# A change to a kernel

A Trainium2 kernel in Tile. Each change is traced through the code before it is run; then its result is given, and at the end why.

## The reference

~~~python
import numpy as np
import jax
import jax.numpy as jnp
def _softmax(x, axis=-1):
    return jax.nn.softmax(x, axis=axis)
def _gelu(x):
    return jax.nn.gelu(x, approximate=True)
def _silu(x):
    return jax.nn.silu(x)
def _sigmoid(x):
    return jax.nn.sigmoid(x)
def _layernorm(x, axis=-1, eps=1e-05):
    m = jnp.mean(x, axis=axis, keepdims=True)
    v = jnp.var(x, axis=axis, keepdims=True)
    return (x - m) / jnp.sqrt(v + eps)
def _scatter_add(tgt, idx, src, axis=0):
    return tgt.at[idx].add(src)
def _segment_sum(src, seg, n):
    return jax.ops.segment_sum(src, seg, n)
kernel_name = 'mk_xattn_seq_d1_seqx_r4_bc1146'
def setup_inputs(seed: int=0):
    np.random.seed(seed)
    _w = jnp.asarray
    def _rec_inputs():
        import jax
        import jax.numpy as jnp
        _rk = jax.random.key(seed)
        x = -0.0003929 + 0.9999 * jax.random.normal(jax.random.fold_in(_rk, 1), (32, 112, 512), jnp.float32)
        _lenS = 112 - jax.random.randint(jax.random.fold_in(_rk, 7), (32,), 0, max(1, 112 // 4) + 1, jnp.int32)
        _lenS2 = 375 - jax.random.randint(jax.random.fold_in(_rk, 8), (32,), 0, max(1, 375 // 4) + 1, jnp.int32)
        _ctx_2048P = jax.random.normal(jax.random.fold_in(_rk, 11), (32, 16, 512), jnp.float32)
        _ctx_2048c = jax.random.dirichlet(jax.random.fold_in(_rk, 511), 0.3 * jnp.ones((16,), jnp.float32), (32, 375))
        _ctx_2048t = jnp.einsum('bsk,bkd->bsd', _ctx_2048c, _ctx_2048P)
        _ctx_2048t = _ctx_2048t * jax.lax.rsqrt(jnp.mean(jnp.square(_ctx_2048t)) + 1e-12) * 0.953939
        ctx_2048 = -8.57375e-05 + 0.999917 * (_ctx_2048t + 0.3 * jax.random.normal(jax.random.fold_in(_rk, 611), (32, 375, 512), jnp.float32))
        _validS = jnp.arange(112)[None, :] < _lenS[:, None]
        _validS2 = jnp.arange(375)[None, :] < _lenS2[:, None]
        _causal = jnp.tril(jnp.ones((112, 112), dtype=bool))
        mask_BxS2_bf1 = jnp.ones((32, 375), dtype=bool)
        return (x, ctx_2048, mask_BxS2_bf1)
    x, ctx_2048, mask_BxS2_bf1 = _rec_inputs()
    def _L0_xattn_setup():
        import jax, jax.numpy as jnp
        import numpy as np
        HIDDEN = 512
        HEADS = 16
        HEAD_DIM = HIDDEN // HEADS
        LN_EPS = 1e-05
        GATE_INIT = 0.5
        def _layer_norm(x, gamma, beta):
            mu = jnp.mean(x, axis=-1, keepdims=True)
            var = jnp.mean(jnp.square(x - mu), axis=-1, keepdims=True)
            return (x - mu) * jax.lax.rsqrt(var + LN_EPS) * gamma + beta
        key = jax.random.key(seed)
        ks = jax.random.split(key, 8)
        B, T_TEXT, T_AUDIO = (4, 512, 375)
        s = 0.02
        return {'hidden_states': jax.random.normal(ks[0], (B, T_TEXT, HIDDEN), jnp.float32), 'audio_kv': jax.random.normal(ks[1], (B, T_AUDIO, HIDDEN), jnp.float32), 'audio_attention_mask': jnp.ones((B, T_AUDIO), dtype=bool), 'Wq': jax.random.normal(ks[2], (HIDDEN, HIDDEN), jnp.float32) * s, 'Wk': jax.random.normal(ks[3], (HIDDEN, HIDDEN), jnp.float32) * s, 'Wv': jax.random.normal(ks[4], (HIDDEN, HIDDEN), jnp.float32) * s, 'Wo': jax.random.normal(ks[5], (HIDDEN, HIDDEN), jnp.float32) * s, 'ln_gamma': jnp.ones((HIDDEN,), jnp.float32), 'ln_beta': jnp.zeros((HIDDEN,), jnp.float32), 'gate': jnp.array([GATE_INIT], jnp.float32)}
    _L0_xattn_all = _L0_xattn_setup()
    _L0_xattn_in = {k: v for k, v in _L0_xattn_all.items() if k in ('Wq', 'Wk', 'Wv', 'Wo', 'ln_gamma', 'ln_beta', 'gate')}
    del _L0_xattn_all
    return {'x': x, 'ctx_2048': ctx_2048, 'mask_BxS2_bf1': mask_BxS2_bf1, 'L0_xattn_Wq': _L0_xattn_in['Wq'], 'L0_xattn_Wk': _L0_xattn_in['Wk'], 'L0_xattn_Wv': _L0_xattn_in['Wv'], 'L0_xattn_Wo': _L0_xattn_in['Wo'], 'L0_xattn_ln_gamma': _L0_xattn_in['ln_gamma'], 'L0_xattn_ln_beta': _L0_xattn_in['ln_beta'], 'L0_xattn_gate': _L0_xattn_in['gate']}
def reference(x, ctx_2048, mask_BxS2_bf1, L0_xattn_Wq, L0_xattn_Wk, L0_xattn_Wv, L0_xattn_Wo, L0_xattn_ln_gamma, L0_xattn_ln_beta, L0_xattn_gate):
    import jax
    import jax.numpy as jnp
    def _L0_xattn_ref(hidden_states, audio_kv, audio_attention_mask, Wq, Wk, Wv, Wo, ln_gamma, ln_beta, gate):
        import jax, jax.numpy as jnp
        import numpy as np
        HIDDEN = 512
        HEADS = 16
        HEAD_DIM = HIDDEN // HEADS
        LN_EPS = 1e-05
        GATE_INIT = 0.5
        def _layer_norm(x, gamma, beta):
            mu = jnp.mean(x, axis=-1, keepdims=True)
            var = jnp.mean(jnp.square(x - mu), axis=-1, keepdims=True)
            return (x - mu) * jax.lax.rsqrt(var + LN_EPS) * gamma + beta
        B, Tt, D = hidden_states.shape
        Ta = audio_kv.shape[1]
        scale = HEAD_DIM ** (-0.5)
        a = _layer_norm(audio_kv, ln_gamma, ln_beta)
        Q = (hidden_states @ Wq.T).reshape(B, Tt, HEADS, HEAD_DIM).transpose(0, 2, 1, 3)
        K = (a @ Wk.T).reshape(B, Ta, HEADS, HEAD_DIM).transpose(0, 2, 1, 3)
        V = (a @ Wv.T).reshape(B, Ta, HEADS, HEAD_DIM).transpose(0, 2, 1, 3)
        scores = jnp.einsum('bhtd,bhsd->bhts', Q, K) * scale
        mask = audio_attention_mask[:, None, None, :]
        scores = jnp.where(mask, scores, jnp.float32(-jnp.inf))
        attn = jax.nn.softmax(scores, axis=-1)
        out = jnp.einsum('bhts,bhsd->bhtd', attn, V)
        out = out.transpose(0, 2, 1, 3).reshape(B, Tt, D)
        out = out @ Wo.T
        return hidden_states + jnp.tanh(gate) * out
    x = _L0_xattn_ref(x, ctx_2048, mask_BxS2_bf1, L0_xattn_Wq, L0_xattn_Wk, L0_xattn_Wv, L0_xattn_Wo, L0_xattn_ln_gamma, L0_xattn_ln_beta, L0_xattn_gate)
    return x
_drawn_inputs = setup_inputs
def setup_inputs(seed=0):
    import zlib
    import numpy as np
    out = dict(_drawn_inputs(seed))
    spreads = {'L0_xattn_ln_gamma': (1.0, 0.6), 'L0_xattn_ln_beta': (0.0, 0.8)}
    factors = {'L0_xattn_Wq': 8.0, 'L0_xattn_Wk': 8.0}
    for name, (base, spread) in spreads.items():
        noise = np.random.default_rng([zlib.crc32(name.encode()), seed]).standard_normal(out[name].shape)
        drawn = base * np.exp(spread * noise) if base else spread * noise
        out[name] = jnp.asarray(drawn.astype(out[name].dtype))
    for name, factor in factors.items():
        out[name] = (out[name] * factor).astype(out[name].dtype)
    return out
~~~

## The kernel

This version passes the check below.

~~~python
import math
from contextlib import ExitStack
import concourse.bass as bass
import concourse.tile as tile
from concourse import mybir
from concourse.masks import make_identity
from concourse._compat import with_exitstack
F32 = mybir.dt.float32
F32R = mybir.dt.float32r
F16 = mybir.dt.float16
U32 = mybir.dt.uint32
AF = mybir.ActivationFunctionType
ALU = mybir.AluOpType
AX = mybir.AxisListType
PSUM = bass.MemoryType.PSUM
G = 4
H = 16
HD = 32
KT = 4
NC3 = 3
CP = 125
CW = 126
NS = NC3 * CW
KP = NS + 2
VP = 2 * HD + 2
BIG = 32768.0
EXP_MASK = 0x7F800000
LOG_TOP = 12.0 * math.log(2.0)
EPS = 1e-5
@with_exitstack
def xattn_kernel(
    ctx: ExitStack,
    tc: tile.TileContext,
    x: bass.AP,
    cx: bass.AP,
    mask: bass.AP,
    wq: bass.AP,
    wk: bass.AP,
    wv: bass.AP,
    wo: bass.AP,
    gamma: bass.AP,
    beta: bass.AP,
    gate: bass.AP,
    out: bass.AP,
):
    nc = tc.nc
    B, NQ, D = x.shape
    NG = B // G
    GQ = G * NQ
    AW = GQ + 16
    ctx.enter_context(tc.manual_schedule())
    keep = ctx.enter_context(tc.tile_pool(name="keep", bufs=1))
    ps_pj = ctx.enter_context(tc.tile_pool(name="ps_pj", bufs=3, space=PSUM))
    ps_qk = ctx.enter_context(tc.tile_pool(name="ps_qk", bufs=2, space=PSUM))
    ps_mx = ctx.enter_context(tc.tile_pool(name="ps_mx", bufs=2, space=PSUM))
    ps_av = ctx.enter_context(tc.tile_pool(name="ps_av", bufs=1, space=PSUM))
    def kt(shape, dt, name):
        return keep.tile(shape, dt, name=name, tag=name)
    seq = [0]
    def nm(s):
        seq[0] += 1
        return f"{s}_{seq[0]}"
    def bank():
        return ps_pj.tile([128, 512], F32, name=nm("pj"), tag="pj")
    ident = kt([128, 128], F32, "ident")
    make_identity(nc, ident)
    wT = {}
    for w in "kvqo":
        wT[w] = (kt([128, KT, D], F32R, f"w{w}h"), kt([128, KT, D], F32R, f"w{w}l"))
    bk = kt([128, KT], F32, "bk")
    bv = kt([128, KT], F32, "bv")
    qmx = kt([128, 1], F32, "qmx")
    tg = kt([128, 1], F32, "tg")
    mbias = kt([128, NC3, B], F32, "mbias")
    mrow = kt([B, KP], F16, "mrow")
    kst = [kt([100, H, KP], F16, f"kst{i}") for i in range(2)]
    qst = [kt([100, H, NQ], F16, f"qst{i}") for i in range(3)]
    vct = [kt([128, NC3, H, VP], F16, f"vct{i}") for i in range(2)]
    aTh = kt([128, KT, NC3, CW], F32R, "aTh")
    aTl = kt([128, KT, NC3, CW], F32R, "aTl")
    khi = kt([128, KT, KP], F16, "khi")
    klo = kt([128, KT, KP], F16, "klo")
    NAT = 6
    ath = [kt([128, AW], F16, f"ath{i}") for i in range(NAT)]
    atl = [kt([128, AW], F16, f"atl{i}") for i in range(NAT)]
    x_pool = ctx.enter_context(tc.tile_pool(name="x_pool", bufs=1))
    cx_pool = ctx.enter_context(tc.tile_pool(name="cx_pool", bufs=2))
    def load_ctx(b):
        t = cx_pool.tile([128, NC3, D], F32, name=nm("cx"), tag="cx")
        src = cx[b].rearrange("(p c) f -> p c f", c=NC3)
        nc.sync.dma_start(out=t[0:112], in_=src[0:112])
        nc.sync.dma_start(out=t[112:CP], in_=src[112:CP])
        return t
    st = {}
    st["cx", 0] = load_ctx(0)
    with tc.tile_pool(name="prep", bufs=1) as prep:
        gb = prep.tile([128, D], F32, name="gb")
        bb = prep.tile([128, D], F32, name="bb")
        nat = {w: prep.tile([128, KT, D], F32, name=f"nat_{w}") for w in "kv"}
        nat["q"] = nat["k"]
        nat["o"] = nat["v"]
        tmp = prep.tile([128, KT, D], F32, name="wtmp")
        def load_perm(t, w):
            for j in range(4):
                nc.sync.dma_start(
                    out=t[32 * j : 32 * j + 32],
                    in_=w[128 * j : 128 * j + 128].rearrange("(m d) i -> d m i", d=HD),
                )
        def load_nat(t, w):
            nc.sync.dma_start(out=t, in_=w.rearrange("(m p) i -> p m i", p=128))
        load_perm(nat["k"], wk)
        nc.sync.dma_start(out=gb, in_=gamma.partition_broadcast(128))
        nc.sync.dma_start(out=bb, in_=beta.partition_broadcast(128))
        load_nat(nat["v"], wv)
        mk = prep.tile([B, CP * NC3], mybir.dt.uint8, name="mk")
        nc.sync.dma_start(out=mk, in_=mask)
        gt = prep.tile([128, 1], F32, name="gt")
        nc.sync.dma_start(out=gt, in_=gate.partition_broadcast(128))
        for t in kst:
            nc.gpsimd.memset(t[96:100], 1.0)
            nc.gpsimd.memset(t[96:98], BIG)
        for t in qst:
            nc.gpsimd.memset(t[96:100], BIG)
        for t in vct:
            nc.gpsimd.memset(t[:, :, :, HD : HD + 1], 1.0)
        nc.gpsimd.memset(aTh[:, :, :, CP:CW].bitcast(F32), 0.0)
        nc.gpsimd.memset(aTl[:, :, :, CP:CW].bitcast(F32), 0.0)
        nc.gpsimd.memset(khi[:, :, NS:KP], 0.0)
        nc.gpsimd.memset(klo[:, :, NS:KP], 0.0)
        for t in ath + atl:
            nc.gpsimd.memset(t[:, GQ:AW], 0.0)
        nc.scalar.activation(tg, gt, AF.Tanh)
        def scales(w, bias):
            mx = prep.tile([128, KT], F32, name=f"mx_{w}")
            ab = prep.tile([128, KT], F32, name=f"ab_{w}")
            p2 = prep.tile([128, KT], F32, name=f"p2_{w}")
            up = prep.tile([128, KT], F32, name=f"up_{w}")
            dn = prep.tile([128, KT], F32, name=f"dn_{w}")
            n = nat[w]
            nc.vector.tensor_tensor(tmp, n, bb.unsqueeze(1).broadcast_to([128, KT, D]), op=ALU.mult)
            nc.vector.tensor_reduce(out=bias, in_=tmp, axis=AX.X, op=ALU.add)
            nc.vector.tensor_tensor(n, n, gb.unsqueeze(1).broadcast_to([128, KT, D]), op=ALU.mult)
            nc.vector.tensor_reduce(out=mx, in_=n, axis=AX.X, op=ALU.max, apply_absolute_value=True)
            nc.vector.tensor_scalar(out=ab, in0=bias, scalar1=-1.0, scalar2=None, op0=ALU.mult)
            nc.vector.tensor_tensor(ab, ab, bias, op=ALU.max)
            nc.vector.scalar_tensor_tensor(out=mx, in0=mx, scalar=float(D), in1=ab, op0=ALU.mult, op1=ALU.add)
            nc.vector.tensor_scalar(out=mx, in0=mx, scalar1=1e-30, scalar2=None, op0=ALU.max)
            nc.vector.tensor_scalar(
                out=p2.bitcast(U32), in0=mx.bitcast(U32), scalar1=EXP_MASK, scalar2=None, op0=ALU.bitwise_and
            )
            nc.vector.reciprocal(up, p2)
            nc.vector.tensor_scalar(out=up, in0=up, scalar1=1024.0, scalar2=None, op0=ALU.mult)
            nc.vector.tensor_scalar(out=dn, in0=p2, scalar1=1.0 / 1024.0, scalar2=None, op0=ALU.mult)
            nc.vector.tensor_tensor(bias, bias, up, op=ALU.mult)
            for m in range(KT):
                nc.vector.tensor_scalar(out=n[:, m], in0=n[:, m], scalar1=up[:, m : m + 1], scalar2=None, op0=ALU.mult)
            return dn
        def transposed(w, rows=None):
            hi, lo = wT[w]
            for k in range(KT):
                p = bank()
                for m in range(KT):
                    nc.tensor.transpose(
                        p[:, 128 * m : 128 * m + 128], nat[w][:, m, 128 * k : 128 * k + 128], ident
                    )
                if rows is None:
                    nc.scalar.copy(hi[:, k], p)
                    nc.vector.tensor_tensor(lo[:, k], p, hi[:, k], op=ALU.subtract)
                else:
                    s = rows[:, k : k + 1]
                    nc.scalar.activation(hi[:, k], p, AF.Copy, scale=s)
                    nc.vector.scalar_tensor_tensor(
                        out=lo[:, k], in0=p, scalar=s, in1=hi[:, k], op0=ALU.mult, op1=ALU.subtract
                    )
        dk = scales("k", bk)
        transposed("k")
        load_perm(nat["q"], wq)
        dv = scales("v", bv)
        transposed("v")
        load_nat(nat["o"], wo)
        for m in range(KT):
            nc.vector.tensor_scalar(
                out=nat["q"][:, m], in0=nat["q"][:, m], scalar1=dk[:, m : m + 1], scalar2=None, op0=ALU.mult
            )
        transposed("q")
        def spread_max(dst, col):
            p = bank()
            n = col.shape[0]
            nc.tensor.matmul(p[:, :n], col.broadcast_to([n, 128]), ident[:n, :n], start=True, stop=True)
            nc.vector.tensor_reduce(out=dst, in_=p[:, :n], axis=AX.X, op=ALU.max)
        qm = prep.tile([128, 1], F32, name="qm")
        nc.vector.tensor_reduce(out=qm, in_=nat["q"], axis=AX.XY, op=ALU.max, apply_absolute_value=True)
        spread_max(qmx, qm)
        nc.vector.tensor_scalar(out=qmx, in0=qmx, scalar1=float(D), scalar2=None, op0=ALU.mult)
        mf = prep.tile([B, NC3, CW], F32, name="mf")
        nc.vector.memset(mf, 0.0)
        nc.vector.tensor_copy(mf[:, :, 0:CP], mk.rearrange("b (p c) -> b c p", c=NC3))
        nc.vector.memset(mrow, 0.0)
        nc.vector.tensor_scalar(
            out=mrow[:, 0:NS].rearrange("b (c p) -> b c p", c=NC3),
            in0=mf,
            scalar1=BIG,
            scalar2=-BIG,
            op0=ALU.mult,
            op1=ALU.add,
        )
        p = bank()
        for c in range(NC3):
            nc.tensor.transpose(p[:CW, c * B : c * B + B], mf[:, c], ident[:B, :B])
        nc.vector.tensor_scalar(
            out=mbias[:CW],
            in0=p[:CW, : NC3 * B].rearrange("p (c b) -> p c b", c=NC3),
            scalar1=1e30,
            scalar2=-1e30,
            op0=ALU.mult,
            op1=ALU.add,
        )
        nc.vector.tensor_scalar(out=mbias[:CW], in0=mbias[:CW], scalar1=LOG_TOP, scalar2=None, op0=ALU.add)
        transposed("o", rows=dv)
    q_pool = ctx.enter_context(tc.tile_pool(name="q_pool", bufs=2))
    xt_pool = ctx.enter_context(tc.tile_pool(name="xt_pool", bufs=1))
    w_pool = ctx.enter_context(tc.tile_pool(name="w_pool", bufs=2))
    e_pool = ctx.enter_context(tc.tile_pool(name="e_pool", bufs=2))
    o_pool = ctx.enter_context(tc.tile_pool(name="o_pool", bufs=1))
    def split3(p, lhs, rhs, n=None):
        pairs = ((0, 0), (0, 1), (1, 0))
        fns = []
        for i, (a, b) in enumerate(pairs):
            for k in range(KT):
                first, last = i == 0 and k == 0, i == 2 and k == KT - 1
                fns.append((lhs(a, k), rhs(b, k), first, last))
        for l, r, f, s in fns:
            nc.tensor.matmul(p, l, r, start=f, stop=s)
    def ln_stats(b):
        t = st["cx", b]
        s6 = w_pool.tile([128, NC3, 6], F32, name=nm("s6"), tag="s6")
        mv = w_pool.tile([128, NC3, 2], F32, name=nm("mv"), tag="mv")
        rs = w_pool.tile([128, NC3], F32, name=nm("rs"), tag="rs")
        ve = w_pool.tile([128, NC3], F32, name=nm("ve"), tag="ve")
        for c in range(NC3):
            nc.vector.bn_stats(out=s6[:CP, c], in_=t[:CP, c])
            nc.vector.bn_aggr(out=mv[:CP, c], in_=s6[:CP, c])
        nc.gpsimd.tensor_scalar(out=ve[:CP], in0=mv[:CP, :, 1], scalar1=EPS, scalar2=None, op0=ALU.add)
        nc.gpsimd.tensor_tensor(rs[:CP], ve[:CP], mhalf[:CP], op=ALU.pow)
        st["ln", b] = (mv, rs)
    def ln_apply(b):
        t = st["cx", b]
        mv, rs = st["ln", b]
        for c in range(NC3):
            nc.vector.tensor_scalar(
                out=t[:CP, c],
                in0=t[:CP, c],
                scalar1=mv[:CP, c, 0:1],
                scalar2=rs[:CP, c : c + 1],
                op0=ALU.subtract,
                op1=ALU.mult,
            )
    mhalf = kt([128, NC3], F32, "mhalf")
    nc.gpsimd.memset(mhalf, -0.5)
    def t_chunk(b, c):
        t = st["cx", b]
        p = bank()
        for k in range(KT):
            nc.tensor.transpose(p[:, 128 * k : 128 * k + CP], t[:CP, c, 128 * k : 128 * k + 128], ident[:CP, :CP])
        pv = p.rearrange("p (k s) -> p k s", k=KT)[:, :, 0:CP]
        nc.scalar.copy(aTh[:, :, c, 0:CP], pv)
        nc.vector.tensor_tensor(aTl[:, :, c, 0:CP], pv, aTh[:, :, c, 0:CP], op=ALU.subtract)
    def k_proj(b, m):
        p = bank()
        a = (aTh, aTl)
        split3(
            p[:, :NS],
            lambda i, k: wT["k"][i][:, k, 128 * m : 128 * m + 128],
            lambda i, k: a[i][:, k].rearrange("p c s -> p (c s)"),
        )
        nc.scalar.activation(khi[:, m, 0:NS], p[:, :NS], AF.Identity, bias=bk[:, m : m + 1])
        nc.vector.scalar_tensor_tensor(
            out=klo[:, m, 0:NS], in0=p[:, :NS], scalar=bk[:, m : m + 1], in1=khi[:, m, 0:NS], op0=ALU.add, op1=ALU.subtract
        )
    def k_stack(b):
        t = kst[b % 2]
        nc.sync.dma_start(out=t[96:97], in_=mrow[b : b + 1].unsqueeze(1).broadcast_to([1, H, KP]))
        for r, s in ((0, khi), (64, khi), (32, klo)):
            for j in range(4):
                nc.sync.dma_start(out=t[r : r + 32, 4 * j : 4 * j + 4], in_=s[32 * j : 32 * j + 32])
    def v_proj(b, c):
        p = bank()
        a = (aTh, aTl)
        split3(
            p[:CP],
            lambda i, k: a[i][:, k, c, 0:CP],
            lambda i, k: wT["v"][i][:, k],
        )
        v = vct[b % 2]
        pv = p[:CP].rearrange("p (h d) -> p h d", h=H)
        nc.scalar.copy(v[:CP, c, :, 0:HD], pv)
        nc.vector.tensor_tensor(v[:CP, c, :, HD + 1 : VP - 1], pv, v[:CP, c, :, 0:HD], op=ALU.subtract)
    def q_load(g):
        t = x_pool.tile([128, G, D], F32, name=nm("x"), tag="x")
        nc.sync.dma_start(out=t[:NQ], in_=x[G * g : G * g + G].rearrange("b q f -> q b f"))
        st["x", g] = t
    def q_scale(g):
        t = st["x", g]
        ax = w_pool.tile([128, 1], F32, name=nm("ax"), tag="ax")
        d = q_pool.tile([128, 1], F32, name=nm("d"), tag="d")
        sc = q_pool.tile([128, 1], F32, name=nm("sc"), tag="sc", bufs=3)
        nc.vector.tensor_reduce(out=ax[:NQ], in_=t[:NQ], axis=AX.XY, op=ALU.max, apply_absolute_value=True)
        spread_max(d, ax[:NQ])
        nc.vector.tensor_scalar(out=d, in0=d, scalar1=qmx, scalar2=1e-30, op0=ALU.mult, op1=ALU.max)
        nc.vector.tensor_scalar(
            out=sc.bitcast(U32), in0=d.bitcast(U32), scalar1=EXP_MASK, scalar2=None, op0=ALU.bitwise_and
        )
        nc.vector.reciprocal(d, sc)
        nc.vector.tensor_scalar(out=d, in0=d, scalar1=1024.0, scalar2=None, op0=ALU.mult)
        nc.vector.tensor_scalar(
            out=sc, in0=sc, scalar1=1.0 / (1024.0 * math.sqrt(HD)), scalar2=None, op0=ALU.mult
        )
        st["d", g] = d
        st["sc", g] = sc
        st["xT", g] = tuple(xt_pool.tile([128, KT, GQ], F32R, name=nm("xT"), tag=f"xT{i}") for i in range(2))
        st["q", g] = tuple(q_pool.tile([128, G, KT, NQ], F16, name=nm("q"), tag=f"q{i}") for i in range(2))
    def q_trans(g, k):
        t = st["x", g]
        hi, lo = st["xT", g]
        p = bank()
        for i in range(G):
            nc.tensor.transpose(
                p[:, NQ * i : NQ * i + NQ], t[:NQ, i, 128 * k : 128 * k + 128], ident[:NQ, :NQ]
            )
        nc.scalar.copy(hi[:, k], p[:, :GQ])
        nc.vector.tensor_tensor(lo[:, k], p[:, :GQ], hi[:, k], op=ALU.subtract)
    def q_proj(g, m):
        p = bank()
        xT = st["xT", g]
        split3(
            p[:, :GQ],
            lambda i, k: wT["q"][i][:, k, 128 * m : 128 * m + 128],
            lambda i, k: xT[i][:, k],
        )
        hi, lo = st["q", g]
        d = st["d", g]
        pv = p[:, :GQ].rearrange("p (b q) -> p b q", b=G)
        nc.scalar.activation(hi[:, :, m], pv, AF.Copy, scale=d)
        nc.vector.scalar_tensor_tensor(
            out=lo[:, :, m], in0=pv, scalar=d, in1=hi[:, :, m], op0=ALU.mult, op1=ALU.subtract
        )
    def q_stack(b):
        g, i = divmod(b, G)
        hi, lo = st["q", g]
        t = qst[b % 3]
        for r, s in ((0, hi), (32, hi), (64, lo)):
            for j in range(4):
                nc.sync.dma_start(out=t[r : r + 32, 4 * j : 4 * j + 4], in_=s[32 * j : 32 * j + 32, i])
    def max_head(b, h):
        if h == 0:
            st["M", b] = w_pool.tile([128, H], F32, name=nm("M"), tag="M")
        p = ps_mx.tile([128, 512], F32, name=nm("mx"), tag="mx")
        nc.tensor.matmul(p[:NQ, :NS], qst[b % 3][:97, h], kst[b % 2][:97, h, 0:NS], start=True, stop=True)
        nc.vector.tensor_reduce(out=st["M", b][:NQ, h : h + 1], in_=p[:NQ, :NS], axis=AX.X, op=ALU.max)
    def max_rows(b):
        p = bank()
        nc.tensor.transpose(p[:H, :NQ], st["M", b][:NQ], ident[:NQ, :NQ])
        mm = w_pool.tile([H, 2, NQ], F16, name=nm("mm"), tag="mm")
        nc.vector.tensor_scalar(out=mm[:, 0], in0=p[:H, :NQ], scalar1=-1.0 / BIG, scalar2=None, op0=ALU.mult)
        nc.vector.scalar_tensor_tensor(
            out=mm[:, 1], in0=mm[:, 0], scalar=-BIG, in1=p[:H, :NQ], op0=ALU.mult, op1=ALU.subtract
        )
        t = qst[b % 3]
        for r in range(2):
            nc.sync.dma_start(out=t[97 + r : 98 + r], in_=mm[:, r])
    def at_slot(b, g, c):
        return (3 * (4 * b + g) + c) % NAT
    def qk(b, g, c):
        p = ps_qk.tile([128, 512], F32, name=nm("qk"), tag="qk")
        k, q = kst[b % 2], qst[b % 3]
        for i in range(4):
            h = 4 * g + i
            nc.tensor.matmul(
                p[:, NQ * i : NQ * i + NQ], k[:99, h, CW * c : CW * c + 128], q[:99, h], start=True, stop=True
            )
        s = at_slot(b, g, c)
        e = e_pool.tile([128, GQ], F32, name=nm("e"), tag="e")
        sc = st["sc", b // G][:CP]
        bi = mbias[:CP, c, b : b + 1]
        nc.scalar.activation(e[:CP], p[:CP, :GQ], AF.Exp, bias=bi, scale=sc)
        nc.scalar.activation(ath[s][:CP, :GQ], p[:CP, :GQ], AF.Exp, bias=bi, scale=sc)
        nc.gpsimd.tensor_tensor(atl[s][:CP, :GQ], e[:CP], ath[s][:CP, :GQ], op=ALU.subtract)
    def av(b, g):
        if g == 0:
            st["o", b] = o_pool.tile([128, H, HD], F32, name=nm("o"), tag="o", bufs=2)
        p = ps_av.tile([128, 4, VP], F32, name=nm("av"), tag="av")
        v = vct[b % 2]
        for i in range(4):
            h = 4 * g + i
            for c in range(NC3):
                s = at_slot(b, g, c)
                nc.tensor.matmul(
                    p[:, i, 0 : VP - 1], ath[s][:CP, NQ * i : NQ * i + 128], v[:CP, c, h, 0 : VP - 1],
                    start=c == 0, stop=False, skip_group_check=True,
                )
            for c in range(NC3):
                s = at_slot(b, g, c)
                nc.tensor.matmul(
                    p[:, i, 0 : HD + 1], atl[s][:CP, NQ * i : NQ * i + 128], v[:CP, c, h, 0 : HD + 1],
                    start=False, stop=c == 2, skip_group_check=True,
                )
        t = w_pool.tile([128, 4, HD], F32, name=nm("t"), tag="t")
        u = w_pool.tile([128, 4, HD], F32, name=nm("u"), tag="u")
        r = w_pool.tile([128, 4, 1], F32, name=nm("r"), tag="r")
        nc.scalar.copy(t[:NQ], p[:NQ, :, HD + 1 : VP - 1])
        nc.vector.reciprocal(r[:NQ], p[:NQ, :, HD : HD + 1])
        nc.vector.tensor_tensor(u[:NQ], p[:NQ, :, 0:HD], t[:NQ], op=ALU.add)
        nc.vector.tensor_tensor(
            st["o", b][:NQ, 4 * g : 4 * g + 4], u[:NQ], r[:NQ].broadcast_to([NQ, 4, HD]), op=ALU.mult
        )
    def o_trans(b):
        xf = w_pool.tile([128, D], F32, name=nm("xf"), tag="xf")
        nc.sync.dma_start(out=xf[:NQ], in_=x[b])
        st["xf", b] = xf
        p = bank()
        o = st["o", b].rearrange("p h d -> p (h d)")
        for k in range(KT):
            nc.tensor.transpose(p[:, NQ * k : NQ * k + NQ], o[:NQ, 128 * k : 128 * k + 128], ident[:NQ, :NQ])
        oT = tuple(o_pool.tile([128, KT, NQ], F32R, name=nm("oT"), tag=f"oT{i}") for i in range(2))
        st["oT", b] = oT
        for k in range(KT):
            pk = p[:, NQ * k : NQ * k + NQ]
            nc.scalar.activation(oT[0][:, k], pk, AF.Identity, bias=bv[:, k : k + 1])
            nc.vector.scalar_tensor_tensor(
                out=oT[1][:, k], in0=pk, scalar=bv[:, k : k + 1], in1=oT[0][:, k], op0=ALU.add, op1=ALU.subtract
            )
    def o_proj(b):
        p = bank()
        oT = st["oT", b]
        split3(p[:NQ], lambda i, k: oT[i][:, k], lambda i, k: wT["o"][i][:, k])
        xf = st["xf", b]
        nc.vector.scalar_tensor_tensor(
            out=xf[:NQ], in0=p[:NQ], scalar=tg[:NQ], in1=xf[:NQ], op0=ALU.mult, op1=ALU.add
        )
        nc.sync.dma_start(out=out[b], in_=xf[:NQ])
    q_load(0)
    if B > 1:
        st["cx", 1] = load_ctx(1)
    ln_stats(0)
    ln_apply(0)
    for c in range(NC3):
        t_chunk(0, c)
    q_scale(0)
    for k in range(KT):
        q_trans(0, k)
    for m in range(KT):
        q_proj(0, m)
    if NG > 1:
        q_load(1)
    q_stack(0)
    for t in range(B + 2):
        units = []
        def put(pos, fn, *a):
            units.append((pos, len(units), fn, a))
        pos = 0.0
        if t < B:
            for m in range(KT):
                put(pos, k_proj, t, m)
                pos += 1.92
            put(pos - 0.01, k_stack, t)
            if t:
                put(1.0, q_stack, t)
            for c in range(NC3):
                put(pos, v_proj, t, c)
                pos += 2.6
                if t + 1 < B:
                    put(pos, t_chunk, t + 1, c)
                    pos += 0.45
            for h in range(H):
                put(11.0 + h * 0.68, max_head, t, h)
            put(22.4, max_rows, t)
            if t + 1 < B:
                put(0.5, ln_stats, t + 1)
                put(3.0, ln_apply, t + 1)
                pass
            if t + 2 < B:
                put(17.2, lambda b: st.__setitem__(("cx", b), load_ctx(b)), t + 2)
            g, r = divmod(t, G)
            g += 1
            if g < NG:
                if r == 0:
                    put(16.9, q_scale, g)
                    for k in range(KT):
                        put(17.0 + 0.01 * k, q_trans, g, k)
                if r == 1 and g + 1 < NG:
                    put(17.0, q_load, g + 1)
                put(20.3, q_proj, g, r)
        if 0 <= t - 2 < B:
            put(17.0, o_trans, t - 2)
            put(17.6, o_proj, t - 2)
        if 0 <= t - 1 < B:
            b = t - 1
            seqs = []
            for g in range(4):
                for c in range(NC3):
                    seqs.append((qk, b, g, c))
                    if g and c == 1:
                        seqs.append((av, b, g - 1))
            for i, s in enumerate(seqs):
                put(3.2 + i * (19.0 / len(seqs)), *s)
            put(22.3, av, b, 3)
        units.sort(key=lambda u: (u[0], u[1]))
        for _, _, fn, a in units:
            fn(*a)
_INS = (
    "x",
    "ctx_2048",
    "mask_BxS2_bf1",
    "L0_xattn_Wq",
    "L0_xattn_Wk",
    "L0_xattn_Wv",
    "L0_xattn_Wo",
    "L0_xattn_ln_gamma",
    "L0_xattn_ln_beta",
    "L0_xattn_gate",
)
def kernel(**inputs):
    import numpy as _np
    import concourse.bacc as _bacc
    from concourse.bass_utils import run_bass_kernel_spmd as _run
    nc = _bacc.Bacc("TRN2", target_bir_lowering=False, num_devices=1)
    arrays, args = {}, []
    for name in _INS:
        a = _np.ascontiguousarray(inputs[name])
        if a.dtype == _np.bool_:
            a = a.view(_np.uint8)
        arrays[f"in_{name}_dram"] = a
        args.append(nc.dram_tensor(f"in_{name}_dram", a.shape, mybir.dt.from_np(a.dtype), kind="ExternalInput").ap())
    shape = tuple(inputs["x"].shape)
    args.append(nc.dram_tensor("out_0_dram", shape, F32, kind="ExternalOutput").ap())
    with tile.TileContext(nc) as tc:
        xattn_kernel(tc, *args)
    r = _run(nc, [arrays], core_ids=[0])
    return r.results[0]["out_0_dram"]
~~~

## The check

Each version is built for the chip and then run in the instruction-level simulator with its race detector on. The run must end, and the outputs must be finite and agree with the reference within bounds. A version can fail by a data race, a semaphore race, a deadlock, NaN or inf, wrong values, a read of memory that it has not written, or a refusal by the build. The simulator fills memory that was never written with NaN and refuses most reads of bytes that still belong to an earlier tile. Tile gives a tile its slot at its first write; tiles of one tag take their slots in the order in which the code first writes them, while other ready work may be reordered; a deadlock over slots is found when the kernel is built. The race detector takes semaphore waits and drains, with what follows from them, as order. Queue order serves between TensorE's matmuls and transposes, except in the row-tile case below; on another engine it does not order a compute instruction's write after an earlier compute instruction's read, whatever the distance. It also counts as data races, when nothing orders them, two engines on one PSUM bank and 32-partition quadrant, reads included; two matmuls from different row tiles of one tiling mode into one bank and quadrant; and two Pool instructions in which different Q7 cores both read or both write the same 16 partitions, the cores being counted from each operand's start partition. A wait on an engine's compute instruction covers its earlier compute instructions. Most reads of SBUF or PSUM bytes last written under another tensor's name are refused, padding included.

## Change 1, to the kernel above

~~~diff
--- before.py
+++ after.py
@@ -92,7 +92,9 @@
         nc.sync.dma_start(out=t[112:CP], in_=src[112:CP])
         return t
     st = {}
-    st["cx", 0] = load_ctx(0)
+    def load_next(b):
+        st["cx", b] = load_ctx(b)
+    load_next(0)
     with tc.tile_pool(name="prep", bufs=1) as prep:
         gb = prep.tile([128, D], F32, name="gb")
         bb = prep.tile([128, D], F32, name="bb")
@@ -220,10 +222,10 @@
     q_pool = ctx.enter_context(tc.tile_pool(name="q_pool", bufs=2))
     xt_pool = ctx.enter_context(tc.tile_pool(name="xt_pool", bufs=1))
     w_pool = ctx.enter_context(tc.tile_pool(name="w_pool", bufs=2))
-    e_pool = ctx.enter_context(tc.tile_pool(name="e_pool", bufs=2))
+    e_pool = ctx.enter_context(tc.tile_pool(name="e_pool", bufs=3))
     o_pool = ctx.enter_context(tc.tile_pool(name="o_pool", bufs=1))
-    def split3(p, lhs, rhs, n=None):
-        pairs = ((0, 0), (0, 1), (1, 0))
+    def split3(p, lhs, rhs, data_left=True):
+        pairs = ((0, 0), (0, 1), (1, 0)) if data_left else ((0, 0), (1, 0), (0, 1))
         fns = []
         for i, (a, b) in enumerate(pairs):
             for k in range(KT):
@@ -272,6 +274,7 @@
             p[:, :NS],
             lambda i, k: wT["k"][i][:, k, 128 * m : 128 * m + 128],
             lambda i, k: a[i][:, k].rearrange("p c s -> p (c s)"),
+            data_left=False,
         )
         nc.scalar.activation(khi[:, m, 0:NS], p[:, :NS], AF.Identity, bias=bk[:, m : m + 1])
         nc.vector.scalar_tensor_tensor(
@@ -336,6 +339,7 @@
             p[:, :GQ],
             lambda i, k: wT["q"][i][:, k, 128 * m : 128 * m + 128],
             lambda i, k: xT[i][:, k],
+            data_left=False,
         )
         hi, lo = st["q", g]
         d = st["d", g]
@@ -387,7 +391,7 @@
         nc.gpsimd.tensor_tensor(atl[s][:CP, :GQ], e[:CP], ath[s][:CP, :GQ], op=ALU.subtract)
     def av(b, g):
         if g == 0:
-            st["o", b] = o_pool.tile([128, H, HD], F32, name=nm("o"), tag="o", bufs=2)
+            st["o", b] = o_pool.tile([128, H, HD], F32, name=nm("o"), tag="o")
         p = ps_av.tile([128, 4, VP], F32, name=nm("av"), tag="av")
         v = vct[b % 2]
         for i in range(4):
@@ -440,7 +444,7 @@
         nc.sync.dma_start(out=out[b], in_=xf[:NQ])
     q_load(0)
     if B > 1:
-        st["cx", 1] = load_ctx(1)
+        load_next(1)
     ln_stats(0)
     ln_apply(0)
     for c in range(NC3):
@@ -453,60 +457,53 @@
     if NG > 1:
         q_load(1)
     q_stack(0)
-    for t in range(B + 2):
-        units = []
-        def put(pos, fn, *a):
-            units.append((pos, len(units), fn, a))
-        pos = 0.0
-        if t < B:
-            for m in range(KT):
-                put(pos, k_proj, t, m)
-                pos += 1.92
-            put(pos - 0.01, k_stack, t)
-            if t:
-                put(1.0, q_stack, t)
+    units = []
+    def put(pos, fn, *a):
+        units.append((pos, len(units), fn, a))
+    L = 22.7
+    for t in range(B):
+        z = t * L
+        for m in range(KT):
+            put(z + 1.92 * m, k_proj, t, m)
+        put(z + 7.6, k_stack, t)
+        for c in range(NC3):
+            put(z + 7.7 + 3.05 * c, v_proj, t, c)
+            if t + 1 < B:
+                put(z + 10.3 + 3.05 * c, t_chunk, t + 1, c)
+        for h in range(H):
+            put(z + 15.5 + h * 0.9, max_head, t, h)
+        put(z + 15.5 + 16 * 0.9, max_rows, t)
+        if t:
+            put(z + 1.0, q_stack, t)
+        if t + 1 < B:
+            put(z + 2.0, ln_stats, t + 1)
+            put(z + 5.0, ln_apply, t + 1)
+        if t + 2 < B:
+            put(z + 17.2, load_next, t + 2)
+        g, r = divmod(t, G)
+        g += 1
+        if g < NG:
+            if r == 0:
+                put(z + 0.3, q_scale, g)
+                for k in range(KT):
+                    put(z + 1.93 + 1.92 * k, q_trans, g, k)
+            if r == 1 and g + 1 < NG:
+                put(z + 17.0, q_load, g + 1)
+            put(z + 20.3, q_proj, g, r)
+        put(z + 2 * L + 13.4, o_trans, t)
+        put(z + 2 * L + 17.0, o_proj, t)
+        seqs = []
+        for hg in range(4):
             for c in range(NC3):
-                put(pos, v_proj, t, c)
-                pos += 2.6
-                if t + 1 < B:
-                    put(pos, t_chunk, t + 1, c)
-                    pos += 0.45
-            for h in range(H):
-                put(11.0 + h * 0.68, max_head, t, h)
-            put(22.4, max_rows, t)
-            if t + 1 < B:
-                put(0.5, ln_stats, t + 1)
-                put(3.0, ln_apply, t + 1)
-                pass
-            if t + 2 < B:
-                put(17.2, lambda b: st.__setitem__(("cx", b), load_ctx(b)), t + 2)
-            g, r = divmod(t, G)
-            g += 1
-            if g < NG:
-                if r == 0:
-                    put(16.9, q_scale, g)
-                    for k in range(KT):
-                        put(17.0 + 0.01 * k, q_trans, g, k)
-                if r == 1 and g + 1 < NG:
-                    put(17.0, q_load, g + 1)
-                put(20.3, q_proj, g, r)
-        if 0 <= t - 2 < B:
-            put(17.0, o_trans, t - 2)
-            put(17.6, o_proj, t - 2)
-        if 0 <= t - 1 < B:
-            b = t - 1
-            seqs = []
-            for g in range(4):
-                for c in range(NC3):
-                    seqs.append((qk, b, g, c))
-                    if g and c == 1:
-                        seqs.append((av, b, g - 1))
-            for i, s in enumerate(seqs):
-                put(3.2 + i * (19.0 / len(seqs)), *s)
-            put(22.3, av, b, 3)
-        units.sort(key=lambda u: (u[0], u[1]))
-        for _, _, fn, a in units:
-            fn(*a)
+                seqs.append((qk, t, hg, c))
+                if hg and c == 1:
+                    seqs.append((av, t, hg - 1))
+        for i, s in enumerate(seqs):
+            put(z + L + 10.5 + i * (18.2 / len(seqs)), *s)
+        put(z + 2 * L + 7.55, av, t, 3)
+    units.sort(key=lambda u: (u[0], u[1]))
+    for _, _, fn, a in units:
+        fn(*a)
 _INS = (
     "x",
     "ctx_2048",
~~~

### Trace

1. The hunks in order.
- `load_next(b)` wraps `load_ctx`: tag `cx`, 2 slots.
- `e_pool` goes from 2 to 3 bufs. `split3` swaps an unused argument for `data_left`, which reorders the pairs.
- `k_proj` and `q_proj` pass `data_left=False`.
- Tag `o` loses `bufs=2` and takes `o_pool`'s 1.
- The preamble uses `load_next(1)`.
- The per-t unit lists become one global list sorted by position, with `L = 22.7`.

2. Space. A third `e` slot adds 448*4 = 1792 bytes per partition and the dropped `o` slot removes 512*4 = 2048, so the net is 256 bytes less. PSUM pools stay at 3+2+2+1 = 8 banks.

3. `split3`. With `data_left=False` the pairs are (0,0),(1,0),(0,1). These are the same three products, with the low stationary part second. `first` is i=0,k=0 and `last` is i=2,k=3, so 12 matmuls form one group with one start and one stop. The Trainium skill (PSUM) says a first matmul with `first_mm` clears the bits and later ones accumulate; the order of the middle ones does not alter that. `v_proj` and `o_proj` keep the default. Only rounding order moves.

4. Does one `o` slot block itself? `seqs` has 15 entries, spaced 18.2/15 = 1.213. `av(.,0)` is index 5, `av(.,1)` is 9, `av(.,2)` is 13 and the last `qk` is 14. Relative to (b+2)L, tile o(b) is filled last by `av(b,3)` at 7.55 and read last by the transposes of `o_trans(b)` at 13.4. The first write of o(b+1) is `av(b+1,0)`, at 10.5+5*1.213 = 16.57. The release comes before the next claim in program order, by 3.2 units. For b=0 that is 58.80 against 61.97; for b=31 nothing follows. No slot cycle.

5. Is `vct[b%2]` overwritten too early? `v_proj(t,0)` sits at tL+7.7 and writes `vct[t%2]`. The last reader of the former contents is `av(t-2,3)`, at (t-2)L+2L+7.55 = tL+7.55. For t=2: 52.95 against 53.10. For t=31: 711.25 against 711.40. Float error is far below 0.15. The read is emitted first, and Tile adds the wait of the ACT and DVE writes on it.

6. `kst[b%2]`. `k_stack(t)` at tL+7.6 follows `k_proj(t,3)` at 5.76. The former contents, for t-2, are read last by `qk(t-2,3,2)` at (t-1)L+10.5+14*1.213 = tL+4.79. `max_head(t-2)` ended at (t-1)L+6.3. Both are earlier. `khi/klo` are rewritten by `k_proj(t+1,0)` at 22.7 after z, after the stacking DMAs at 7.6.

7. `qst[b%3]`. `q_stack(t)` at tL+1.0 replaces t-3, last read at (t-1)L+4.79. `max_head(t,h)` runs at 15.5 to 29.0 and needs `q_stack` at 1.0 and `k_stack` at 7.6: satisfied. `max_rows(t)` at 29.9, which is (t+1)L+7.2, writes rows 97 and 98; `qk(t)` starts at (t+1)L+10.5. Does any exponent see the initial BIG in those rows? No, the rows are emitted 3.3 units before. M(t) is live from 15.5 to 29.9, and M(t+1) starts at 38.2; two slots serve.

8. `aTh/aTl`. `t_chunk(t+1,c)` at 10.3+3.05c overwrites chunk c. Its last reader is `v_proj(t,c)` at 7.7+3.05c, and all `k_proj(t)` end at 5.76. Pairs are 7.7/10.3, 10.75/13.35 and 13.8/16.4. `k_proj(t+1,0)` at 22.7 sees all three chunks.

9. `cx`. cx(t+1) gets `ln_stats` at 2.0, `ln_apply` at 5.0 and its last read at 16.4. `load_next(t+2)` at 17.2 claims the slot of cx(t), last read one period earlier. cx(1) comes from the preamble; cx(31) is loaded at 29L+17.2 and used from 30L+2.0. `mv`, `rs`, `s6`, `ve` are short-lived.

10. Query tiles. For group g, with z = 4(g-1)L, `q_scale` is at 0.3, `q_trans` at 1.93 to 7.69, and `q_proj(g,r)` at rL+20.3.
- x(g), one slot, is last read at 7.69; `q_load(g+1)` is at z+L+17.0. x(1) is loaded before the loop.
- xT(g) is last read at z+3L+20.3; xT(g+1) is first written at z+4L+1.93.
- `q_stack(4g)` at 4gL+1.0 follows `q_proj(g,3)` at (4g-1)L+20.3, so all four m are written. q(g) is read last at (4g+3)L+1.0, and q(g+2) is first written at (4g+4)L+20.3.
- sc(g), three slots, is read by `qk(4g+3)` up to (4g+5)L+4.79; sc(g+3) is written at (4g+8)L+0.3. Moving `q_scale` earlier still leaves room.
- d(g) ends at (4g-1)L+20.3; d(g+2) starts at (4g+4)L+0.3.

11. `ath/atl`, six slots: even groups use 0-2, odd ones 3-5. `qk(b,g+1,0)` overwrites group g-1 after `av(b,g-1)`, since the tuple order puts it after `qk(b,g,1)`. Across batches, `qk(b+1,0,*)` uses 0-2 while `av(b,3)` reads 3-5 and is emitted at 7.55, before 10.5. `qk(b+1,1,*)` reuses 3-5 later. `e` is written by ScalarE and read by Pool on [:CP] within the unit.

12. Tail and output. `o_trans(31)` is at 33L+13.4 and `o_proj(31)` at 33L+17.0. `xf` (2 slots) and `oT` (1 slot) live 3.6 units in each period of 22.7. Position ties such as `q_load` with `o_proj` at 17.0 touch different tiles.

13. New neighbours on Pool: the `ve` and `rs` operations fall between `atl` subtractions. All operands start at partition 0, so each core keeps its own 16 partitions, and reads of another core's output do not occur. The GPSIMD page of the Trainium skill warns only about partitions another core wrote.

14. Weighing: nothing found reads early, claims a slot before its release, or alters the arithmetic. The riskiest accesses are `v_proj(t,0)` over the `vct` that `av(t-2,3)` reads, closed by 7.55 against 7.7, and the single `o` slot, closed by `o_trans` at 13.4 before `av(b+1,0)` at 16.57. The forecast is that the version passes.

Verdict before the run: it passes the check (chance of passing: 93 in 100).

### Result

The version passed the check.

## Why change 1 passed

A near version produced NaN or inf:

~~~text
NonfiniteError: ath5_107 has 1628 nonfinite elements, 2.907142857142857%
~~~

From that version to this one:

~~~diff
--- before.py
+++ after.py
@@ -472,6 +472,6 @@
                 put(z + 10.3 + 3.05 * c, t_chunk, t + 1, c)
         for h in range(H):
-            put(z + 16.2 + h * 1.05, max_head, t, h)
-        put(z + 16.2 + 16 * 1.05, max_rows, t)
+            put(z + 15.5 + h * 0.9, max_head, t, h)
+        put(z + 15.5 + 16 * 0.9, max_rows, t)
         if t:
             put(z + 1.0, q_stack, t)
@@ -500,6 +500,6 @@
                     seqs.append((av, t, hg - 1))
         for i, s in enumerate(seqs):
-            put(z + L + 13.6 + i * (18.8 / len(seqs)), *s)
-        put(z + 2 * L + 11.0, av, t, 3)
+            put(z + L + 10.5 + i * (18.2 / len(seqs)), *s)
+        put(z + 2 * L + 7.55, av, t, 3)
     units.sort(key=lambda u: (u[0], u[1]))
     for _, _, fn, a in units:
~~~

The decisive rule comes from the code: in the merged list the sorted order decides which contents a reader sees of a tile picked by `b % 2`, such as `kst[b % 2]`. Tile then orders accesses in the order in which they are emitted.

The place that breaks is `kst[b % 2]`. In this version the last `qk(b,3,2)` sits at (b+2)L+4.79, and `put(z + 7.6, k_stack, t)` for b+2 comes 2.81 units later, so group 3 reads its own keys. For b=0 that is 50.19 against 53.00. The line that keeps it right is `put(z + L + 10.5 + i * (18.2 / len(seqs)), *s)`.

In the near version that line used 13.6 and 18.8. Index 14 then fell at (b+2)L+8.45, after `k_stack`: 53.85 for b=0. Index 12, `qk(b,3,1)`, at (b+2)L+5.94, was still in time. So only `qk(b,3,2)` took batch b+2's keys, with batch b's row maximum subtracted. `at_slot` gives (12b+11) % 6 = 5, the tile named `ath5`. With `LOG_TOP` already added, a score well above that maximum exceeds the fp16 range: likely inf in 1628 of 125*448 = 56000 elements, the printed share.

The near version also put `av(b,3)` at 11.0, after `v_proj` at 7.7 and 10.75; here 7.55 precedes 7.7.

On a chip. No chip run of this version is shown, and a pass in the simulator leaves that open.

The trace in hindsight. The forecast was right. Step 6 decided it: it places the last `qk` on the old keys at tL+4.79 and `k_stack(t)` at tL+7.6, the very order that the near version inverted. Step 5 closes the narrowest order, 7.55 against 7.7, and steps 4 and 7 to 11 close other rotations. Recounted: 52.95 against 53.10, 58.80 against 61.97, 711.25 against 711.40, and 2048 against 1792 bytes all hold. No step rested on left-out lines. The pass settles the step 7 doubt about stale rows 97 and 98, the single `o` slot, and the earlier `q_scale`, as far as the simulator reaches.

To carry over. When per-iteration unit lists are merged into one list sorted by position, compute for each rotating buffer the last reader's position against the next writer's, one rotation later. Include the last index of every evenly spaced sequence.
